# A change to a kernel

A Trainium2 kernel in raw Bass. Each change is traced through the code before it is run; then its result is given, and at the end why.

## The inputs

From the reference program:

~~~python
kernel_name = 'mk_xattn_ffn_d4_seqx_r8_9ba4a2'
~~~

The reference program's inputs, by name, type and shape:

~~~text
x: float32 [4, 256, 128]
ctx_768: float32 [4, 1601, 96]
mask_BxS_bf1: bool [4, 256]
mask_BxS2_bf1: bool [4, 1601]
mask_BxS_bk0: bool [4, 256]
L0_xattn_Wq: float32 [128, 128]
L0_xattn_Wk: float32 [96, 128]
L0_xattn_Wv: float32 [96, 128]
L0_xattn_W_film_in: float32 [128, 256]
L0_xattn_b_film_in: float32 [256]
L0_xattn_W_film_out: float32 [128, 256]
L0_xattn_b_film_out: float32 [256]
L0_xattn_g_norm_in: float32 [128]
L0_xattn_b_norm_in: float32 [128]
L0_xattn_g_norm_out: float32 [128]
L0_xattn_b_norm_out: float32 [128]
L0_xattn_g_ffn: float32 [128]
L0_xattn_b_ffn: float32 [128]
L0_xattn_W1: float32 [128, 512]
L0_xattn_b1: float32 [512]
L0_xattn_W2: float32 [512, 128]
L0_xattn_b2: float32 [128]
L0_xattn_log_dt: float32 [128]
L0_xattn_A_re: float32 [128, 64]
L0_xattn_A_im: float32 [128, 64]
L0_xattn_C_re: float32 [128, 64]
L0_xattn_C_im: float32 [128, 64]
L0_xattn_D_skip: float32 [128]
L0_xattn_mod_gate: float32 []
L0_ffn_Wq: float32 [128, 128]
L0_ffn_bq: float32 [128]
L0_ffn_Wk: float32 [128, 128]
L0_ffn_bk: float32 [128]
L0_ffn_Wv: float32 [128, 128]
L0_ffn_bv: float32 [128]
L0_ffn_Wo: float32 [128, 128]
L0_ffn_bo: float32 [128]
L0_ffn_router_w: float32 [128, 1]
L0_ffn_router_b: float32 [1]
L0_ffn_W1: float32 [4, 128, 512]
L0_ffn_b1: float32 [4, 512]
L0_ffn_W2: float32 [4, 512, 128]
L0_ffn_b2: float32 [4, 128]
L0_ffn_ln1_g: float32 [128]
L0_ffn_ln1_b: float32 [128]
L0_ffn_ln2_g: float32 [128]
L0_ffn_ln2_b: float32 [128]
L1_xattn_prompt: float32 [1, 64, 128]
L1_xattn_w_prompt: float32 [128, 96]
L1_xattn_w_img: float32 [128, 96]
L1_xattn_w_q: float32 [128, 512]
L1_xattn_w_k: float32 [96, 512]
L1_xattn_w_v: float32 [96, 512]
L1_xattn_w_out: float32 [512, 128]
L1_xattn_b_out: float32 [128]
L1_ffn_shared_w1: float32 [512, 128]
L1_ffn_shared_b1: float32 [512]
L1_ffn_shared_w2: float32 [128, 512]
L1_ffn_shared_b2: float32 [128]
L1_ffn_router_w: float32 [8, 128]
L1_ffn_router_b: float32 [8]
L1_ffn_spec_w1: float32 [8, 512, 128]
L1_ffn_spec_b1: float32 [8, 512]
L1_ffn_spec_w2: float32 [8, 128, 512]
L1_ffn_spec_b2: float32 [8, 128]
L2_xattn_Wq: float32 [128, 128]
L2_xattn_Wkv: float32 [256, 96]
L2_ffn_gate_w: float32 [128, 8]
L2_ffn_gate_b: float32 [8]
L2_ffn_w1: float32 [8, 128, 128]
L2_ffn_b1: float32 [8, 128]
L2_ffn_w2: float32 [8, 128, 128]
L2_ffn_b2: float32 [8, 128]
L2_ffn_w3: float32 [8, 128, 128]
L2_ffn_b3: float32 [8, 128]
L3_xattn_Wq: float32 [128, 128]
L3_xattn_Wk: float32 [128, 96]
L3_xattn_Wv: float32 [128, 96]
L3_xattn_Wo: float32 [128, 128]
L3_ffn_Wg: float32 [128, 8]
L3_ffn_Ws1: float32 [128, 256]
L3_ffn_Ws3: float32 [128, 256]
L3_ffn_Ws2: float32 [256, 128]
L3_ffn_We1: float32 [8, 128, 256]
L3_ffn_We3: float32 [8, 128, 256]
L3_ffn_We2: float32 [8, 256, 128]
~~~

## The kernel

This version passes the check below. Parts that the changes do not touch are left out, as marked.

~~~python
from contextlib import ExitStack
import concourse.bass as bass
from concourse import mybir
F32 = mybir.dt.float32
BF16 = mybir.dt.bfloat16
I32 = mybir.dt.int32
U32 = mybir.dt.uint32
ALU = mybir.AluOpType
ACT = mybir.ActivationFunctionType
AX = mybir.AxisListType
P = 128
B, T, D = 4, 256, 128
NT = T // P
S2, DC = 1601, 96
CT = (S2 + P - 1) // P
LAST = S2 - (CT - 1) * P
CH = 401
S2P = 4 * CH
EPS = 1e-5
TOPK, H0, DH0 = 32, 4, 32
H16, DH16 = 16, 8
NPR = 64
# ... lines 23 to 25 left out
MARK = -3.0e38
MASKED = 1.0e30
RND = 12582912.0
RING = 3
def tile_rows(i, n):
    return min(P, n - i * P)
# ... lines 32 to 39 left out
NCOL = _at
ROWB = {n: i for i, n in enumerate(("g_norm_out", "b_norm_out", "ln1_g", "ln1_b", "ln2_g", "ln2_b"))}
# ... lines 42 to 46 left out
def build(nc, dram):
    with ExitStack() as ctx:
        build_in(nc, dram, ctx)
def build_in(nc, dram, ctx):
    def sb(name, shape, dt=F32):
        return ctx.enter_context(nc.sbuf_tensor(name, shape, dt))
    signal = {}
    def s(name):
        if name not in signal:
            signal[name] = ctx.enter_context(nc.semaphore(name))
        return signal[name]
    def lasting(name):
        return ctx.enter_context(nc.semaphore(name))
# ... lines 60 to 74 left out
    wide = ctx.enter_context(nc.psum_tensor("wide", [P, 4, 512], F32))
    ring = ctx.enter_context(nc.psum_tensor("ring", [P, RING, 512], F32))
    acc = ctx.enter_context(nc.psum_tensor("acc", [P, 512], F32))
    books = {"a": ([], {}), "b": ([], {})}
    now = ["a"]
    def put(pe, name, reader):
        order, number = books[now[0]]
        n = len(order)
        if n >= RING:
            before, count = order[n - RING]
            pe.wait_ge(s("ring_read_" + before), count)
        order.append((reader, 1 + sum(r == reader for r, _ in order)))
        number[name] = n
        return ring[:, n % RING, :]
    def full(e, name):
        number = books[now[0]][1]
        e.wait_ge(s("ring_full"), number[name] + 1)
        return ring[:, number[name] % RING, :]
    def made(e, name):
        order, number = books[now[0]]
        reader, count = order[number[name]]
        e.wait_ge(s("ring_read_" + reader), count)
    def filled(e, name):
        e.wait_ge(s("ring_full"), books[now[0]][1][name] + 1)
# ... lines 99 to 108 left out
    def col(name, i=0, rows=slice(0, P)):
        return cols[rows, COLS[name][0] + i:COLS[name][0] + i + 1]
    def add_row(pe, out, name, n, a=0, rows=P):
        r = ROW1[name]
        pick = w["ident"][0:len(ROW1), r:r + 1].to_broadcast([len(ROW1), rows])
        pe.matmul(out, pick, row1[:, a:a + n], start=True, stop=False)
# ... lines 115 to 118 left out
    KF = sb("KF", [P, 4, P])
    X = sb("X", [P, NT, D])
    XN = sb("XN", [P, NT, D])
    XG = sb("XG", [P, NT, D])
    XNT = sb("XNT", [P, T])
# ... lines 124 to 129 left out
    H = H2[:, 0]
    XS = sb("XS", [P, B, NT, D])
    arena = sb("arena", [P, 18450])
    def carve(at, shape, dt=F32, rows=P):
# ... lines 134 to 147 left out
    def norm_vector(dve, u, src, dst=None):
        dst = XN if dst is None else dst
        for t in range(NT):
            dve.bn_stats(bn6[:, t, :], src[:, t, :]).then_inc(s("norm_stats"), 1)
        dve.wait_ge(s("norm_stats"), NT * (u + 1))
        for t in range(NT):
            dve.bn_aggr(mv[:, t, :], bn6[:, t, :]).then_inc(s("norm_var"), 1)
        dve.wait_ge(s("norm_var"), NT * (u + 1))
        dve.wait_ge(s("norm_rstd"), u + 1)
        for t in range(NT):
            dve.tensor_scalar(dst[:, t, :], src[:, t, :], mv[:, t, 0:1], rstd[:, t:t + 1],
                              ALU.subtract, ALU.mult).then_inc(s("normed"), 1)
    def norm_gpsimd(pool, u):
        pool.wait_ge(s("norm_var"), NT * (u + 1))
        pool.tensor_scalar(veps[:], mv[:, :, 1], EPS, None, ALU.add).then_inc(s("norm_eps"), 1)
        pool.wait_ge(s("norm_eps"), u + 1)
        pool.tensor_tensor(rstd[:], veps[:], neg_half[:], ALU.pow).then_inc(s("norm_rstd"), 1)
    def turn_tensor(pe, name, src, reader):
        bank = put(pe, name, reader)
        for t in range(NT):
            mm = pe.transpose(bank[:, t * P:(t + 1) * P], src[:, t, :], w["ident"][:])
        mm.then_inc(s("ring_full"), 1)
    def norm_tensor(pe, u, src=None):
        pe.wait_ge(s("normed"), NT * (u + 1))
        turn_tensor(pe, ("norm", u), XN if src is None else src, "act")
    def norm_scalar(act, u, dst, affine=None):
        bank = full(act, ("norm", u))
        scale, bias = (col(affine[0]), col(affine[1])) if affine else (1.0, 0.0)
        act.activation(dst, bank[:, 0:T], ACT.Identity, scale=scale, bias=bias).then_inc(s("ring_read_act"), 1)
    def affine_vector(dve, u, g, b, dst, plus=None):
        dve.wait_ge(s("normed"), NT * (u + 1))
        G = rowb[:, ROWB[g], :].unsqueeze(1).to_broadcast([P, NT, D])
# ... lines 180 to 191 left out
    at = 0
    s4_angle, at = carve(at, [16, P])
    s4_round, at = carve(at, [16, P])
    s4_amp2, at = carve(at, [16, P])
    s4_V, at = carve(at, [16, P])
    s4_U, at = carve(at, [16, P])
    s4_amp, at = carve(at, [16, P])
# ... lines 199 to 204 left out
    s4_K, _ = carve(at, [16, P], rows=16)
    KL = XG
    k_dram = nc.dram_tensor("scan_kernel", (16, 16, P), F32, kind="Internal").ap()
# ... lines 208 to 228 left out
        def link(ins):
            done[0] += 1
            ins.then_inc(setup_dve, 1)
            dve.wait_ge(setup_dve, done[0])
# ... lines 233 to 246 left out
        def fraction(out, turns, k, shift):
            link(dve.tensor_scalar(s4["u1"], turns, k, shift, ALU.mult, ALU.add))
            link(dve.tensor_scalar(s4["u2"], s4["u1"], RND, RND, ALU.add, ALU.subtract))
            sub(out, s4["u1"], s4["u2"])
# ... lines 251 to 258 left out
        for out, step, shift in ((s4_V, 1, col("sin_turn")), (s4_U, 16, col("amp_turn")), (s4_angle, 16, col("amp_turn2"))):
# ... lines 260 to 303 left out
    SMALL, AMPS = 6, 32
    SINES = SMALL + AMPS + 3
    def setup_scalar(act):
        done = [0]
        def link(ins):
            done[0] += 1
            ins.then_inc(setup_act, 1)
            act.wait_ge(setup_act, done[0])
        TURN = 6.283185
# ... lines 313 to 316 left out
        for step, amp in ((1, s4_amp), (16, s4_amp2)):
# ... lines 318 to 327 left out
        for c in range(4):
            act.activation(s4_K[:, :, 32 * c:32 * c + 32],
                           wide[0:16, c, :].rearrange("p (d b) -> p b d", b=16), ACT.Copy).then_inc(setup_act, 1)
        act.wait_ge(setup_pe, 2)
        act.activation(ctxT[:, S2:S2 + NPR], ring[0:DC, 0, 0:NPR], ACT.Copy).then_inc(setup_act, 1)
        act.wait_ge(setup_pe, 3)
        act.activation(KF[:], acc[:].rearrange("p (a b) -> p a b", a=4), ACT.Copy).then_inc(setup_act, 1)
        act.wait_ge(setup_act, SINES + 4 + 2)
    def setup_tensor(pe):
# ... lines 337 to 350 left out
    at = 0
    KT, at = carve(at, [S2P])
    QM, at = carve(at, [H0, T])
    W0, at = carve(at, [2, S2P])
    E0, at = carve(at, [2, S2P])
    A0, at = carve(at, [NT, S2P])
    AT, at = carve(at, [CT, P])
    at = H0 * T + S2P
    FS, at = carve(at, [4, T])
    at = H0 * T + 3 * S2P
    CC, at = carve(at, [T], rows=DC)
    C0, at = carve(at, [T])
    XF, at = carve(at, [NT, D])
    Y, at = carve(at, [4, D])
    prod, at = carve(at, [4, 2 * D])
    YT, at = carve(at, [T])
    assert at <= H0 * T + 5 * S2P
    XT = sb("XT", [P, NT, D])
# ... lines 369 to 386 left out
    def context_in(sp, b):
        sp.dma_start(ctxT[:, 0:S2], dram["ctxT"][bass.ds(b, 1)].rearrange("o p n -> p (o n)")).then_inc(ctx_in, 16)
    def vision_mask_in(sp, b):
        sp.dma_start(vmask_int[:], dram["vmask"][bass.ds(b, 1)].rearrange("o p n -> p (o n)")).then_inc(mask_in, 16)
    def context_tm_in(sp, b):
        whole = dram["ctx"][bass.ds(b, 1), 0:(CT - 1) * P, :].rearrange("o (c p) d -> p (o c) d", p=P)
        sp.dma_start(ctx_tm[:, 0:CT - 1, :], whole).then_inc(ctx_tm_in, 16)
        rest = dram["ctx"][bass.ds(b, 1), (CT - 1) * P:S2, :].rearrange("o p d -> p (o d)")
        sp.dma_start(ctx_tm[0:LAST, CT - 1, :], rest).then_inc(ctx_tm_in, 16)
    def l0x_tensor(pe, N, b):
# ... lines 397 to 404 left out
        bank = put(pe, "l0x_q", "act")
        pe.matmul(bank[:, 0:T], w["l0x_Wq"][:], XNT[:], start=True, stop=True).then_inc(s("ring_full"), 1)
        made(pe, "l0x_q")
        pe.wait_ge(s("vmask"), 1)
        def scores(t, h):
            n = t * H0 + h
            if n:
                pe.wait_ge(s("top_marked"), n)
                pe.wait_ge(s("l0x_exp"), n)
            for c in range(4):
                k = slice(c * CH, (c + 1) * CH)
                pe.matmul(wide[:, c, 0:CH], ones_bf[:], vmask_bf[:, k], start=True, stop=False)
                mm = pe.matmul(wide[:, c, 0:CH], QM[:, h, t * P:(t + 1) * P], KT[:, k], start=False, stop=True)
            mm.then_inc(s("top_scores"), 1)
# ... lines 419 to 472 left out
    def turn_back(pe, name, src, reader):
        bank = put(pe, name, reader)
        for t in range(NT):
            mm = pe.transpose(bank[:, t * P:(t + 1) * P], src[:, t * P:(t + 1) * P], w["ident"][:])
        mm.then_inc(s("ring_full"), 1)
    def up_tensor(pe, name, W1, k=4):
        for i in range(2):
            bank = put(pe, (name, i), "act")
            for j in range(2):
                m = 2 * i + j
                mm = pe.matmul(bank[:, j * T:(j + 1) * T], W1[:, m * P:(m + 1) * P], XNT[:], start=True, stop=True)
            mm.then_inc(s("ring_full"), 1)
    def up_scalar(act, name, dst, func, bias):
        for i in range(2):
            bank = full(act, (name, i))
            for j in range(2):
                m = 2 * i + j
                ins = act.activation(dst[:, m, :], bank[:, j * T:(j + 1) * T], func, bias=col(bias[0], bias[1] + m))
            ins.then_inc(s("ring_read_act"), 1)
    def down_tensor(pe, name, bias, W2, k=4, src=None):
        src = H if src is None else src
        bank = put(pe, name, "dve")
        for t in range(NT):
            o = bank[:, t * P:(t + 1) * P]
            if bias:
                add_row(pe, o, bias, P)
            for m in range(k):
                mm = pe.matmul(o, src[:, m, t * P:(t + 1) * P], W2[:, m, :], start=m == 0 and not bias, stop=m == k - 1)
        mm.then_inc(s("ring_full"), 1)
    def l0x_scalar(act, N, b):
        for c in range(4):
            bank = full(act, ("l0x_k", c))
            act.activation(KT[:, c * CH:(c + 1) * CH], bank[:, 0:CH], ACT.Copy).then_inc(s("ring_read_act"), 1)
        norm_scalar(act, 0, XNT[:])
        norm_scalar(act, 1, XNT1[:], ("g_norm_in", "b_norm_in"))
        act.wait_ge(mask_in, 16 * b)
        act.activation(vmask_bf[:, 0:S2], vmask_int[:], ACT.Copy, scale=MASKED, bias=-MASKED).then_inc(s("vmask"), 1)
        bank = full(act, "l0x_q")
        for h in range(H0):
            ins = act.activation(QM[:, h, :], bank[:, 0:T], ACT.Copy, scale=col("head4", h))
        ins.then_inc(s("ring_read_act"), 1)
        def exps(n):
            act.wait_ge(s("top_neg"), n + 1)
            act.wait_ge(s("top_marked"), n + 1)
            if n >= 2:
                act.wait_ge(s("shared"), n - 1)
            act.activation(as4(E0[:, n % 2, :]), scores0, ACT.Exp, bias=neg_max[:, n % 2:n % 2 + 1]).then_inc(s("l0x_exp"), 1)
        def sums(n):
            act.wait_ge(s("top_done"), n + 1)
            if n:
                act.wait_ge(s("top_sum"), n)
            if n >= 2:
                act.wait_ge(s("top_rec"), n - 1)
            act.activation(top_e[:], top[:, n % 2, :], ACT.Exp, bias=neg_max[:, n % 2:n % 2 + 1],
                           accum_out=zsum[:, n % 2:n % 2 + 1]).then_inc(s("top_sum"), 1)
        def mean(t):
            for g0 in range(0, CT, 4):
                bank = full(act, ("l0x_mean", t, g0))
                k, n = (4, P) if g0 + 4 <= CT else (CT - g0, LAST)
                act.activation(AT[0:n, g0:g0 + k, :], bank[0:n, 0:k * P].rearrange("p (k n) -> p k n", k=k),
                               ACT.Copy).then_inc(s("ring_read_act"), 1)
        for n in range(n_top):
            exps(n)
            if n:
                act.wait_ge(s("kept"), n)
                act.wait_ge(s("top_rec"), n)
                i = (n - 1) % 2
                act.activation(E0[:, i, :], E0[:, i, :], ACT.Copy, scale=share[:, i:i + 1]).then_inc(s("scaled"), 1)
            if n == H0 + 1:
                mean(0)
            sums(n)
        mean(1)
        act.wait_ge(s("l0x_mixed"), 2)
        act.activation(CC, acc[0:DC, 0:T], ACT.Copy).then_inc(s("l0x_cc"), 1)
        bank = full(act, "l0x_c")
        act.activation(C0, bank[:, 0:T], ACT.Copy).then_inc(s("ring_read_act"), 1)
        for i in range(2):
            bank = full(act, ("film", i))
# ... lines 551 to 554 left out
        bank = full(act, "xf")
        act.activation(XF.rearrange("p t d -> p (t d)"), bank[:, 0:T], ACT.Copy).then_inc(s("ring_read_act"), 1)
        norm_scalar(act, 2, XNT[:], ("g_ffn", "b_ffn"))
        up_scalar(act, "l0x_h", H, ACT.Gelu, ("l0x_b1", 0))
# ... lines 559 to 577 left out
    def l0x_vector(dve, N, b):
# ... lines 579 to 583 left out
        steps = [0]
        def step(ins):
            steps[0] += 1
            ins.then_inc(s("top_step"), 1)
            dve.wait_ge(s("top_step"), steps[0])
        def recip(n):
            dve.wait_ge(s("top_sum"), n + 1)
            dve.reciprocal(zrec[:, n % 2:n % 2 + 1], zsum[:, n % 2:n % 2 + 1]).then_inc(s("top_z"), 1)
            dve.wait_ge(s("top_z"), n + 1)
            if n >= 2:
                dve.wait_ge(s("scaled"), n - 1)
            dve.tensor_tensor(share[:, n % 2:n % 2 + 1], zrec[:, n % 2:n % 2 + 1], tmask[:, n // H0:n // H0 + 1],
                              ALU.mult).then_inc(s("top_rec"), 1)
# ... lines 597 to 662 left out
    at = 0
    KS, at = carve(at, [3, 1602], BF16)
    KS2, at = carve(at, [2, 1602], BF16)
    QA, at = carve(at, [H16, T], BF16)
    QB, at = carve(at, [H16, T], BF16)
    VA, at = carve(at, [2 * CT, 4, 32])
    PT, at = carve(at, [4, 2 * T])
    qf, at = carve(at, [4, T])
    qr, at = carve(at, [4, T])
    q1, at = carve(at, [4, T], BF16)
    q2, at = carve(at, [4, T], BF16)
    q3, at = carve(at, [4, T], BF16)
    qa, at = carve(at, [4, T], BF16)
    KR, at = carve(at, [2, CH])
    mx = sb("mx", [P, 2, 2 * 4, 2])
    nm = sb("nm", [P, 2 * 4])
    nm_hi = sb("nm_hi", [P, 2 * 4], BF16)
    nm2 = sb("nm2", [P, 2, 8])
    OT = sb("OT", [P, T])
    orec = sb("orec", [P, 2, 4])
    AO = sb("AO", [P, NT, D])
    AOT = OT
    def plan16(nk):
        tiles = (nk + P - 1) // P
        step = nk // 4
        chunks = [(step * c, step if c < 3 else nk - 3 * step) for c in range(4)] if nk > T else [(0, nk)]
        halves = 2 if nk > T else 1
        keys = lambda g: [("k", g, c) for c in range(len(chunks))]
        maxima = lambda g: [("m", g, t, j, h) for j in range(4) for t in range(NT) for h in range(halves)]
        early = keys(0)[:2] if nk > T else []
        steps = early + [("in", 0), ("q", 0), ("q", 1)] + keys(0)[len(early):]
        steps += [("w", 0), ("v", 0), ("b", 0)] + keys(1) + maxima(0) + [("n", 0)]
        for g in range(4):
            main = [("s", g, k, p) for k in range(tiles) for p in range(2)]
            side = [("o", g - 1)] if g else []
            if g < 3:
                side += [("w", g + 1), ("v", g + 1)] + maxima(g + 1) + [("n", g + 1)]
            if g < 2:
                side += keys(g + 2)
            room = max(1, len(main) - 2)
            for i, unit in enumerate(main):
                steps.append(unit)
                if i >= 1:
                    take = -(-len(side) // max(1, room - i))
                    steps += side[:take]
                    side = side[take:]
            steps += side + [("e", g)]
        steps.append(("o", 3))
        return steps, tiles, chunks, halves
    by_head = lambda v: v.rearrange("p (g j) t -> p g j t", g=4)
    def counts():
        return dict(use=0, keys=0, m=0, s=0, n=0, kr=0, g=0, sum=0)
    def heads16_tensor(pe, a, N):
        steps, tiles, chunks, halves = plan16(a["nk"])
        rows, src, name = a["rows"], a["src"], a["name"]
        late = []
        def values_product():
            g, k, n = late.pop(0)
            r = tile_rows(k, a["nk"])
            made(pe, (name, "s", g, k, 1))
            if k == 0:
                if N["g"]:
                    pe.wait_ge(s("ot16"), N["g"])
                N["g"] += 1
            for j in range(4):
                mm = pe.matmul(acc[32 * j:32 * j + 32, 0:T], VA[0:r, (g % 2) * CT + k, j, :],
                               PT[0:r, (n + j // 2) % 4, (j % 2) * T:(j % 2 + 1) * T], start=k == 0, stop=k == tiles - 1)
            mm.then_inc(s("pv16"), 1)
        for step in steps:
            kind, g = step[0], step[1]
            if kind == "in":
                a["enter"](pe)
            elif kind == "q":
                bank = put(pe, (name,) + step, "dve")
                for i in range(2):
                    mm = pe.matmul(bank[:, i * T:(i + 1) * T], a["Wq"][:, 2 * g + i, :], XNT[:], start=True, stop=True)
                mm.then_inc(s("ring_full"), 1)
            elif kind == "k":
                at, n = chunks[step[2]]
                bank = put(pe, (name,) + step, "dve")
                pe.matmul(bank[:, 0:n], a["Wk"][:, g, :], src[0:rows, at:at + n], start=True, stop=True).then_inc(s("ring_full"), 1)
# ... lines 744 to 752 left out
            elif kind == "m":
                _, g, t, j, h = step
                if j == 0 and t == 0 and h == 0:
                    pe.wait_ge(s("ks16"), N["kr"] + len(chunks) * (g + 1))
                    pe.wait_ge(s("qa16"), 4 * (N["use"] + 1))
                if N["m"] >= 2:
                    pe.wait_ge(s("max16"), N["m"] - 1)
                for c in range(len(chunks) // halves):
                    at, n = chunks[2 * h + c][0], chunks[-1][1]
                    mm = pe.matmul(wide[:, 2 * (N["m"] % 2) + c, 0:n], QA[:, 4 * g + j, t * P:(t + 1) * P],
                                   KS[:, g % 3, at:at + n], start=True, stop=True)
                mm.then_inc(s("scores16"), 1)
                N["m"] += 1
# ... lines 766 to 772 left out
            elif kind == "s":
                _, g, k, p = step
                if k == 0 and p == 0:
                    made(pe, (name, "n", g))
                    pe.wait_ge(s("ones16"), 4 * N["use"] + g + 1)
# ... lines 778 to 780 left out
                pair = slice(4 * g + 2 * p, 4 * g + 2 * p + 2)
                pe.matmul(bank[0:r, :], KS[:, g % 3, tile], QA[:, pair, :], start=True, stop=False)
                mm = pe.matmul(bank[0:r, :], KS2[:, g % 2, tile], QB[:, pair, :], start=False, stop=True)
                mm.then_inc(s("ring_full"), 1)
                if p == 1:
                    late.append((g, k, N["s"] - 1))
                    if len(late) > 1:
                        values_product()
                N["s"] += 1
            elif kind == "e":
                while late:
                    values_product()
            elif kind == "o":
                pe.wait_ge(s("ot16"), 4 * N["use"] + g + 1)
                bank = put(pe, (name,) + step, "dve")
                for t in range(NT):
                    mm = pe.transpose(bank[:, t * P:(t + 1) * P], OT[:, t * P:(t + 1) * P], w["ident"][:])
                mm.then_inc(s("ring_full"), 1)
        N["use"] += 1
        N["kr"] += 4 * len(chunks)
    def heads16_scalar(act, a, N):
        steps, tiles, chunks, halves = plan16(a["nk"])
        name = a["name"]
        late = []
        for step in steps:
            kind, g = step[0], step[1]
            if kind == "in":
                norm_scalar(act, a["norm"], XNT[:])
            elif kind == "b":
                act.wait_ge(s("qparts16"), 6 * (N["use"] + 1))
                for j in range(4):
                    act.activation(by_head(QB)[:, :, j, :], q2, ACT.Copy, scale=col("quad_rest", j)).then_inc(s("qb16"), 1)
            elif kind == "k":
                at, n = chunks[step[2]]
                bank = full(act, (name,) + step)
                bias = col(a["bk"], g) if a["bk"] else 0.0
                act.activation(KS[:, g % 3, at:at + n], bank[:, 0:n], ACT.Identity, bias=bias).then_inc(s("hi16"), 1)
            elif kind == "v":
                bank = full(act, (name,) + step)
                if step[1] == 0:
                    act.wait_ge(s("va16"), N["use"] + 1)
                for k0, k1 in ([(0, tiles - 1), (tiles - 1, tiles)] if a["nk"] % P else [(0, tiles)]):
                    r = tile_rows(k1 - 1, a["nk"])
                    ins = act.activation(VA[0:r, (g % 2) * CT + k0:(g % 2) * CT + k1, :, 0:DH16],
                                         bank[0:r, k0 * 32:k1 * 32].rearrange("p (k h d) -> p k h d", h=4, d=DH16),
                                         ACT.Copy)
                ins.then_inc(s("ring_read_act"), 1)
            elif kind == "n":
                bank = full(act, (name,) + step)
                if g == 0:
                    act.wait_ge(s("qb16"), 4 * (N["use"] + 1))
                for j in range(4):
                    ins = act.activation(QB[0:8, 4 * g + j, :], bank[0:8, 0:T], ACT.Copy, scale=col("head8", j, slice(0, 8)))
                ins.then_inc(s("ring_read_act"), 1)
            elif kind == "s":
                _, g, k, p = step
                r = tile_rows(k, a["nk"])
                bank = full(act, (name,) + step)
                if N["s"] >= 4:
                    act.wait_ge(s("pv16"), N["s"] // 2 - 1)
                act.activation(PT[0:r, N["s"] % 4, :], bank[0:r, :], ACT.Exp).then_inc(s("ring_read_act"), 1)
                N["s"] += 1
            elif kind == "e":
                act.wait_ge(s("pv16"), N["s"] // 2)
                if N["g"]:
                    filled(act, a["last_o"] if g == 0 else (name, "o", g - 1))
                act.activation(OT[:], acc[:, 0:T], ACT.Copy).then_inc(s("ot16"), 1)
                N["g"] += 1
            if late:
                _, gk, c = late.pop()
                at, n = chunks[c]
                made(act, (name, "k", gk, c))
                act.activation(KS[64:128, gk % 3, at:at + n], KR[64:128, N["kr"] % 2, 0:n], ACT.Copy).then_inc(s("mid16"), 1)
                N["kr"] += 1
            if kind == "k":
                late.append(step)
        N["use"] += 1
    def heads16_vector(dve, a, N):
        steps, tiles, chunks, halves = plan16(a["nk"])
        name = a["name"]
        for step in steps:
            kind, g = step[0], step[1]
            if kind == "q":
                bank = full(dve, (name,) + step)
                for i in range(2):
                    bias = col(a["bq"], 2 * g + i) if a["bq"] else 0.0
                    ins = dve.tensor_scalar(qf[:, 2 * g + i, :], bank[:, i * T:(i + 1) * T], bias, a["scale"],
                                            ALU.add, ALU.mult)
                ins.then_inc(s("ring_read_dve"), 1)
                if g == 0:
                    continue
                made(dve, (name,) + step)
                flat = lambda v: v.rearrange("p a b -> p (a b)")
                q_step = [6 * N["use"]]
                def link(ins):
                    q_step[0] += 1
                    ins.then_inc(s("qparts16"), 1)
                    dve.wait_ge(s("qparts16"), q_step[0])
# ... lines 879 to 886 left out
            elif kind == "k":
                at, n = chunks[step[2]]
                bank = full(dve, (name,) + step)
                dve.wait_ge(s("hi16"), N["kr"] + 1)
                if N["kr"] >= 2:
                    dve.wait_ge(s("ks16"), N["kr"] - 1)
                bias = col(a["bk"], g, slice(64, 128)) if a["bk"] else 0.0
                dve.scalar_tensor_tensor(KR[64:128, N["kr"] % 2, 0:n], bank[64:128, 0:n], bias,
                                         KS[64:128, g % 3, at:at + n], ALU.add, ALU.subtract).then_inc(s("ring_read_dve"), 1)
                N["kr"] += 1
            elif kind == "w":
                dve.wait_ge(s("ks16"), N["keys"] + len(chunks) * (g + 1))
                if g >= 2:
                    filled(dve, (name, "s", g - 2, tiles - 1, 1))
                dve.tensor_scalar(KS2[:, g % 2, 0:a["nk"]], KS[:, g % 3, 0:a["nk"]], col("not_term0"), col("term0"),
                                  ALU.mult, ALU.add).then_inc(s("ones16"), 1)
            elif kind == "m":
                _, g, t, j, h = step
                n = chunks[-1][1]
                dve.wait_ge(s("scores16"), N["m"] + 1)
                if j == 0 and t == 0 and h == 0 and N["g"]:
                    dve.wait_ge(s("nm16"), 2 * N["g"])
                k = N["m"] % 2
                if halves == 2:
                    dve.tensor_reduce(mx[:, g % 2, 4 * t + j, h:h + 1], wide[:, 2 * k:2 * k + 2, 0:n], AX.XY,
                                      ALU.max).then_inc(s("max16"), 1)
                else:
                    dve.tensor_reduce(mx[:, g % 2, 4 * t + j, 0:1], wide[:, 2 * k, 0:n], AX.X, ALU.max).then_inc(s("max16"), 1)
                N["m"] += 1
            elif kind == "n":
                dve.wait_ge(s("max16"), N["m"])
                if halves == 2:
                    dve.tensor_reduce(nm[:], mx[:, g % 2], AX.X, ALU.max, negate=True).then_inc(s("neg16"), 1)
                else:
                    dve.tensor_scalar(nm[:], mx[:, g % 2, :, 0], -1.0, None, ALU.mult).then_inc(s("neg16"), 1)
                N["g"] += 1
# ... lines 923 to 936 left out
    def heads16_gpsimd(pool, a, N):
        steps, tiles, chunks, halves = plan16(a["nk"])
        name = a["name"]
        norm_gpsimd(pool, a["norm"])
        if a["after"]:
            pool.wait_ge(s(a["after"][0]), a["after"][1])
        pool.memset(VA[:], 1.0).then_inc(s("va16"), 1)
        for step in steps:
            kind, g = step[0], step[1]
            if kind == "k":
                at, n = chunks[step[2]]
                pool.wait_ge(s("va16"), N["use"] + 1)
                if N["g"]:
                    pool.wait_ge(s("nm16"), 2 * N["g"])
                pool.wait_ge(s("mid16"), N["kr"] + 1)
                pool.tensor_tensor(KS[96:128, g % 3, at:at + n], KR[96:128, N["kr"] % 2, 0:n],
                                   KS[96:128, g % 3, at:at + n], ALU.subtract).then_inc(s("ks16"), 1)
                N["kr"] += 1
            elif kind == "n":
                pool.wait_ge(s("ks16"), N["kr"])
                pool.wait_ge(s("neg16"), N["g"] + 1)
                if N["g"]:
# ... lines 959 to 966 left out
    SLOTS = 4
    ER = sb("ER", [P, SLOTS, 1024])
    comb = sb("comb", [P, NT, 9])
    FA = sb("FA", [P, NT, D])
    rk = sb("rk", [P, 6, NT])
    AFF = {"l0f": (0, 4), "l1f": (4, 9), "l3f": (0, 9)}
    def experts_sync(sp, name):
        first, count = AFF[name]
        width = dram[name + "_E"].shape[2]
        for e in range(count):
            i = first + e
            if i >= SLOTS:
                filled(sp, ("expert_y", i - SLOTS))
            sp.dma_start(ER[:, i % SLOTS, 0:width], dram[name + "_E"][e]).then_inc(s(f"expert_in{i % SLOTS}"), 16)
    def experts_tensor(pe, name):
        first, count = AFF[name]
        def up(e):
            i = first + e
            pe.wait_ge(s(f"expert_in{i % SLOTS}"), 16 * (i // SLOTS + 1))
            up_tensor(pe, ("expert_h", i), ER[:, i % SLOTS, 0:512])
        def down(e):
            i = first + e
            made(pe, (("expert_h", i), 1))
            W2 = ER[:, i % SLOTS, 512:1024].rearrange("p (m n) -> p m n", m=4)
            down_tensor(pe, ("expert_y", i), f"{name}_b2_{e}", W2, src=H2[:, i % 2])
# ... lines 992 to 996 left out
    def experts_scalar(act, name, func):
        first, count = AFF[name]
        for e in range(count):
            i = first + e
            up_scalar(act, ("expert_h", i), H2[:, i % 2], func, (name + "_b1", 4 * e))
# ... lines 1002 to 1024 left out
    def l0f_enter(pe):
        norm_tensor(pe, 4, XT)
        made(pe, ("norm", 4))
    def l0f_tensor(pe, N):
# ... lines 1029 to 1040 left out
        for t in range(NT):
            add_row(pe, bank[:, t:t + 1], "small", 1)
            mm = pe.matmul(bank[:, t:t + 1], XNT[:, t * P:(t + 1) * P], w["l0f_router"][:], start=False, stop=True)
        mm.then_inc(s("ring_full"), 1)
        experts_tensor(pe, "l0f")
    def l0f_scalar(act, N):
        heads16_scalar(act, L0F, N)
        bank = full(act, "l0f_aot")
        act.activation(AOT[:], bank[:, 0:T], ACT.Copy).then_inc(s("ring_read_act"), 1)
        norm_scalar(act, 5, XNT[:], ("ln1_g", "ln1_b"))
        experts_scalar(act, "l0f", ACT.Relu)
    def l0f_gpsimd(pool, N):
        heads16_gpsimd(pool, L0F, N)
        norm_gpsimd(pool, 5)
        norm_gpsimd(pool, 6)
# ... lines 1056 to 1065 left out
        def link(ins):
            base[0] += 1
            ins.then_inc(s("route"), 1)
            dve.wait_ge(s("route"), base[0])
# ... lines 1070 to 1087 left out
    at = 0
    K1, at = carve(at, [2, N1])
    K1b, at = carve(at, [2, N1 + 1], BF16)
    V1, at = carve(at, [2 * CT1, P])
    Q1m, at = carve(at, [H1, T])
    Q1b, at = carve(at, [H1, T], BF16)
    PT1, at = carve(at, [4, 2 * T])
    S1, at = carve(at, [2, 2 * T])
    O1T, at = carve(at, [4, T])
    z1, at = carve(at, [T])
    LAG = 2
    mx1 = sb("mx1", [P, 2, 2 * 2, 2])
    nm1 = sb("nm1", [P, 2 * 2])
    nm1_hi = sb("nm1_hi", [P, 2 * 2], BF16)
    nm1_2 = sb("nm1_2", [P, 2, 4])
    nm1T = sb("nm1T", [4, 2, T], BF16)
    ones_f = sb("ones_f", [P, DH1])
    chunks1 = [(481 * c, min(481, N1 - 481 * c)) for c in range(4)]
    HP = H1 // 2
    def plan8():
        prepare = lambda m: [("k", m, c) for c in range(4)] + [("v", m, c) for c in range(4)]
        maxima = lambda m: [("m", m, i, t, h) for i in range(2) for t in range(NT) for h in range(2)]
        steps = [("i", 0)] + [("q", m) for m in range(HP)] + prepare(0) + maxima(0) + [("n", 0)]
        for m in range(HP):
            main = [("s", m, k) for k in range(CT1)]
            side = prepare(m + 1) + maxima(m + 1) + [("n", m + 1)] if m < HP - 1 else []
            for i, unit in enumerate(main):
                steps.append(unit)
                if m and i == LAG + 1:
                    steps.append(("z", m - 1))
                take = -(-len(side) // max(1, len(main) - 1 - i))
                steps += side[:take]
                side = side[take:]
            steps += side + [("e", m)]
        return steps + [("z", HP - 1)]
    def l1x_tensor(pe, N):
        norm_tensor(pe, 7)
        made(pe, ("norm", 7))
        late, n_max = [], 0
        def values_product():
            m, k = late.pop(0)
            r = tile_rows(k, N1)
            made(pe, ("l1x", "s", m, k))
            if k == 0 and m:
                pe.wait_ge(s("o1"), m)
            n = m * CT1 + k
            for i in range(2):
                half = slice(i * DH1, (i + 1) * DH1)
                mm = pe.matmul(acc[half, 0:T], V1[0:r, (m % 2) * CT1 + k, half], PT1[0:r, n % 4, i * T:(i + 1) * T],
                               start=k == 0, stop=k == CT1 - 1)
            mm.then_inc(s("pv1"), 1)
        for step in plan8():
            kind, m = step[0], step[1]
            if kind == "i":
                bank = put(pe, ("l1x",) + step, "act")
                pe.matmul(bank[0:DC, 0:T], w["l1x_w_img"][:], XNT[:], start=True, stop=True).then_inc(s("ring_full"), 1)
            elif kind == "q":
                bank = put(pe, ("l1x",) + step, "act")
                pe.matmul(bank[:, 0:T], w["l1x_w_q"][:, m * P:(m + 1) * P], XNT[:], start=True, stop=True).then_inc(s("ring_full"), 1)
            elif kind == "k":
                if m == 0 and step[2] == 0:
                    made(pe, ("l1x", "i", 0))
                a, n = chunks1[step[2]]
                bank = put(pe, ("l1x",) + step, "act")
                pe.matmul(bank[:, 0:n], w["l1x_w_k"][:, m * P:(m + 1) * P], ctxT[:, a:a + n],
                          start=True, stop=True).then_inc(s("ring_full"), 1)
            elif kind == "v":
                bank = put(pe, ("l1x",) + step, "act")
                for k in range(4 * step[2], 4 * step[2] + 4):
                    r = tile_rows(k, N1)
                    mm = pe.matmul(bank[0:r, (k % 4) * P:(k % 4 + 1) * P], ctxT[:, k * P:k * P + r],
                                   w["l1x_w_v"][:, m * P:(m + 1) * P], start=True, stop=True)
                mm.then_inc(s("ring_full"), 1)
            elif kind == "m":
                _, m, i, t, h = step
                if (i, t, h) == (0, 0, 0):
                    made(pe, ("l1x", "k", m, 3))
                    pe.wait_ge(s("q1b"), 1)
                if n_max >= 2:
# ... lines 1167 to 1179 left out
            elif kind == "s":
# ... lines 1181 to 1187 left out
                pe.matmul(bank[0:r, :], K1[:, m % 2, k * P:k * P + r], Q1m[:, 2 * m:2 * m + 2, :],
                          start=False, stop=True).then_inc(s("ring_full"), 1)
                late.append((m, k))
                if len(late) > LAG:
                    values_product()
            elif kind == "e":
                while late:
                    values_product()
            elif kind == "z":
                pe.wait_ge(s("summed1"), (m + 1) * CT1)
                bank = put(pe, ("l1x",) + step, "dve")
                for i in range(2):
                    mm = pe.matmul(bank[i * DH1:(i + 1) * DH1, 0:T], ones_f[:], S1[:, m % 2, i * T:(i + 1) * T],
                                   start=True, stop=True)
                mm.then_inc(s("ring_full"), 1)
        pe.wait_ge(s("o1_whole"), HP)
        down_tensor(pe, "l1x_y", "b_out", w["l1x_w_out"], src=O1T)
    def l1x_scalar(act, N):
        norm_scalar(act, 7, XNT[:])
        n = 0
        for step in plan8():
            kind, m = step[0], step[1]
            if kind in "mz":
                continue
            if kind == "e":
                act.wait_ge(s("pv1"), CT1 * (m + 1))
                act.activation(O1T[:, m, :], acc[:, 0:T], ACT.Copy).then_inc(s("o1"), 1)
                continue
            bank = full(act, ("l1x",) + step)
            if kind == "i":
                act.activation(ctxT[:, S2 + NPR:N1], bank[0:DC, 0:T], ACT.Copy).then_inc(s("ring_read_act"), 1)
            elif kind == "q":
                for i in range(2):
                    ins = act.activation(Q1m[:, 2 * m + i, :], bank[:, 0:T], ACT.Copy, scale=col("half", i))
                ins.then_inc(s("ring_read_act"), 1)
            elif kind == "k":
                a, k = chunks1[step[2]]
                act.activation(K1[:, m % 2, a:a + k], bank[:, 0:k], ACT.Copy)
                act.activation(K1b[:, m % 2, a:a + k], bank[:, 0:k], ACT.Copy).then_inc(s("ring_read_act"), 1)
            elif kind == "v":
                at = (m % 2) * CT1 + 4 * step[2]
                for k0, k1, r in ([(0, 4, P)] if step[2] < 3 else [(0, 3, P), (3, 4, tile_rows(CT1 - 1, N1))]):
                    ins = act.activation(V1[0:r, at + k0:at + k1, :],
                                         bank[0:r, k0 * P:k1 * P].rearrange("p (k d) -> p k d", d=P), ACT.Copy)
                ins.then_inc(s("ring_read_act"), 1)
            elif kind == "n":
                act.activation(nm1T[:, m % 2, :], bank[0:4, 0:T], ACT.Copy).then_inc(s("ring_read_act"), 1)
            elif kind == "s":
                r = tile_rows(step[2], N1)
                if n >= 4:
                    act.wait_ge(s("pv1"), n - 3)
                    act.wait_ge(s("summed1"), n - 3)
                act.activation(PT1[0:r, n % 4, :], bank[0:r, :], ACT.Exp).then_inc(s("ring_read_act"), 1)
                n += 1
    def l1x_gpsimd(pool, N):
        norm_gpsimd(pool, 7)
        n = 0
        for step in plan8():
            kind, m = step[0], step[1]
            if kind == "s":
# ... lines 1248 to 1251 left out
                if step[2] == 0:
                    if m >= 2:
                        filled(pool, ("l1x", "z", m - 2))
                    ins = pool.tensor_copy(S1[:, m % 2, :], PT1[:, n % 4, :])
                else:
                    ins = pool.tensor_tensor(S1[0:r, m % 2, :], S1[0:r, m % 2, :], PT1[0:r, n % 4, :], ALU.add)
                ins.then_inc(s("summed1"), 1)
# ... lines 1259 to 1268 left out
    def l1x_vector(dve, N):
        norm_vector(dve, 7, X)
        n_max = 0
        for step in plan8():
            kind, m = step[0], step[1]
            if kind == "q" and m == HP - 1:
                made(dve, ("l1x",) + step)
                dve.tensor_copy(Q1b.rearrange("p a b -> p (a b)"), Q1m.rearrange("p a b -> p (a b)")).then_inc(s("q1b"), 1)
# ... lines 1277 to 1309 left out
    def chain(e, name, start=0):
        done = [start]
        def link(ins):
            done[0] += 1
            ins.then_inc(s(name), 1)
            e.wait_ge(s(name), done[0])
        return link
    def best_two(dve, link):
        for t in range(NT):
            link(dve.max(best8[:, t, :], lg[:, t, :]))
            link(dve.max_index(idx8[:, t, :], best8[:, t, :], lg[:, t, :]))
        link(dve.tensor_copy(idxf[:], idx8[:, :, 0:2]))
        for t in range(NT):
            link(dve.tensor_scalar(ind[:, t, :], w["iota8"][:], idxf[:, t, 0:1], None, ALU.is_equal))
            link(dve.scalar_tensor_tensor(ind[:, t, :], w["iota8"][:], idxf[:, t, 1:2], ind[:, t, :],
                                          ALU.is_equal, ALU.add))
    def logits_tensor(pe, name, W, bias_at, reader="dve"):
        bank = put(pe, name, reader)
        for t in range(NT):
            o = bank[:, 8 * t:8 * t + 8]
            if bias_at is not None:
                add_row(pe, o, "small", 8, bias_at)
            mm = pe.matmul(o, XNT[:, t * P:(t + 1) * P], W[:], start=bias_at is None, stop=True)
        mm.then_inc(s("ring_full"), 1)
    def l1f_tensor(pe, N):
        norm_tensor(pe, 8)
        made(pe, ("norm", 8))
        logits_tensor(pe, "l1f_lg", w["l1f_router"], 8)
        experts_tensor(pe, "l1f")
    def l1f_scalar(act, N):
        norm_scalar(act, 8, XNT[:])
        act.wait_ge(s("l1f_max"), 1)
        for t in range(NT):
            act.activation(le[:, t, :], lg[:, t, :], ACT.Exp, bias=nmax[:, t:t + 1]).then_inc(s("l1f_exp"), 1)
        experts_scalar(act, "l1f", ACT.Gelu_apprx_tanh)
    def l1f_gpsimd(pool, N):
        norm_gpsimd(pool, 8)
# ... lines 1347 to 1369 left out
    def l2x_enter(pe):
        pe.wait_ge(s("masked"), 2)
        turn_tensor(pe, ("norm", 9), XN, "act")
        made(pe, ("norm", 9))
    def l2x_tensor(pe, N):
        heads16_tensor(pe, L2X, N)
    def l2x_scalar(act, N):
        heads16_scalar(act, L2X, N)
    def l2x_gpsimd(pool, N):
        heads16_gpsimd(pool, L2X, N)
    def l2x_vector(dve, N, b):
        norm_vector(dve, 9, X, XG)
        dve.tensor_copy(pmask[:], pmask_int[:, bass.ds(b, 1)].rearrange("p o t -> p (o t)")).then_inc(s("pmask"), 1)
        dve.wait_ge(s("pmask"), 1)
        dve.wait_ge(s("normed"), NT * 10)
        for t in range(NT):
            dve.tensor_scalar(XN[:, t, :], XG[:, t, :], pmask[:, t:t + 1], None, ALU.mult).then_inc(s("masked"), 1)
        heads16_vector(dve, L2X, N)
        made(dve, ("l2x", "o", 3))
        dve.tensor_tensor(X[:], X[:], AO[:], ALU.add).then_inc(s("x_l2x"), 1)
        dve.wait_ge(s("x_l2x"), 1)
    at = 0
    HA, at = carve(at, [8, T])
    HB, at = carve(at, [8, T])
    YE, at = carve(at, [8, NT * D])
    GL, at = carve(at, [T], rows=8)
    GE, at = carve(at, [T], rows=8)
# ... lines 1397 to 1399 left out
    WT = sb("WT", [P, NT, 8])
    INDT = sb("INDT", [8, B, T])
    VACC = sb("VACC", [P, 8])
    def l2f_tensor(pe, N):
        norm_tensor(pe, 10)
        made(pe, ("norm", 10))
        bank = put(pe, "l2f_lg", "act")
        pe.matmul(bank[0:8, 0:T], w["l2f_gate"][:], XNT[:], start=True, stop=True).then_inc(s("ring_full"), 1)
        for e in range(0, 8, 2):
            bank = put(pe, ("l2f_1", e), "act")
# ... lines 1410 to 1442 left out
    def l2f_scalar(act, N, b):
# ... lines 1444 to 1457 left out
        bank = full(act, "l2f_ind")
        act.activation(INDT[:, bass.ds(b, 1), :].rearrange("p o t -> p (o t)"), bank[0:8, 0:T], ACT.Copy).then_inc(s("ring_read_act"), 1)
    def l2f_gpsimd(pool, N):
        norm_gpsimd(pool, 10)
# ... lines 1462 to 1483 left out
    IT = sb("IT", [8, T])
    def l3x_enter(pe):
        norm_tensor(pe, 0)
        made(pe, ("norm", 0))
# ... lines 1488 to 1505 left out
    def l3_scalar(act, N, b):
        act.activation(IT[:], INDT[:, bass.ds(b, 1), :].rearrange("p o t -> p (o t)"), ACT.Copy).then_inc(s("indT"), 1)
        bank = full(act, "v8")
        act.activation(V8[:], bank[0:8, 0:P], ACT.Copy).then_inc(s("ring_read_act"), 1)
        heads16_scalar(act, L3X, N)
        bank = full(act, "l3x_aot")
        act.activation(AOT[:], bank[:, 0:T], ACT.Copy).then_inc(s("ring_read_act"), 1)
    def l3_gpsimd(pool, N):
        heads16_gpsimd(pool, L3X, N)
    def l3_vector(dve, N, b):
        bank = full(dve, "l2f_out")
        dve.tensor_tensor(X[:], XS[:, bass.ds(b, 1)].rearrange("p o t d -> p (o t) d"),
                          bank[:, 0:T].rearrange("p (t d) -> p t d", t=NT), ALU.add).then_inc(s("ring_read_dve"), 1)
        made(dve, "l2f_out")
        norm_vector(dve, 0, X)
        heads16_vector(dve, L3X, N)
        bank = full(dve, "l3x_wo")
        flat = lambda v: v[:].rearrange("p t d -> p (t d)")
        dve.tensor_tensor(flat(X), flat(X), bank[:, 0:T], ALU.add).then_inc(s("ring_read_dve"), 1)
        made(dve, "l3x_wo")
# ... lines 1526 to 1531 left out
        def up(e):
            pe.wait_ge(s(f"expert_in{e % SLOTS}"), 16 * (e // SLOTS + 1))
            for part, reader in ((0, "act"), (1, "dve")):
                bank = put(pe, ("l3f_up", e, part), reader)
                for m in range(2):
                    a = part * T + m * P
                    mm = pe.matmul(bank[:, m * T:(m + 1) * T], ER[:, e % SLOTS, a:a + P], XNT[:], start=True, stop=True)
                mm.then_inc(s("ring_full"), 1)
        def down(e):
            made(pe, ("l3f_up", e, 1))
            W2 = ER[:, e % SLOTS, 512:768].rearrange("p (m n) -> p m n", m=2)
            down_tensor(pe, ("expert_y", e), None, W2, k=2, src=H2[:, e % 2])
# ... lines 1544 to 1548 left out
    def l3f_scalar(act, N):
        norm_scalar(act, 1, XNT[:])
        bank = full(act, "l3f_lg")
        act.activation(le[:].rearrange("p t d -> p (t d)"), bank[:, 0:16], ACT.Exp, scale=-1.0).then_inc(s("ring_read_act"), 1)
        for e in range(AFF["l3f"][1]):
            bank = full(act, ("l3f_up", e, 0))
            if e >= 2:
                made(act, ("l3f_up", e - 2, 1))
            act.activation(G3[:, e % 2].rearrange("p m t -> p (m t)"), bank, ACT.Silu).then_inc(s("ring_read_act"), 1)
    def l3f_gpsimd(pool, N):
        norm_gpsimd(pool, 1)
# ... lines 1560 to 1600 left out
    def leave(e, b, clears=False):
        e.sem_inc(pass_done, 1)
        if clears:
            e.wait_ge(pass_done, 5 * b)
            e.sem_inc(pass_cleared, 1)
            for sem in list(signal.values()):
                e.sem_clear(sem)
            e.sem_inc(pass_cleared, 1)
        e.wait_ge(pass_cleared, 2 * b)
        e.sem_inc(pass_left, 1)
    @block.tensor
    def _(pe):
        setup_tensor(pe)
        now[0] = "a"
        with pe.Fori(1, B + 1) as b:
            N = counts()
# ... lines 1617 to 1624 left out
        with pe.Fori(B + 1, 2 * B + 1) as b:
            N = counts()
# ... lines 1627 to 1659 left out
    def _(act):
        setup_scalar(act)
        now[0] = "a"
        with act.Fori(1, B + 1) as b:
            N = counts()
# ... lines 1665 to 1672 left out
        with act.Fori(B + 1, 2 * B + 1) as b:
            N = counts()
# ... lines 1675 to 1678 left out
    def _(pool):
        now[0] = "a"
        with pool.Fori(1, B + 1) as b:
            N = counts()
# ... lines 1683 to 1690 left out
        with pool.Fori(B + 1, 2 * B + 1) as b:
            N = counts()
# ... lines 1693 to 1696 left out
    def _(dve):
        setup_vector(dve)
        now[0] = "a"
        with dve.Fori(1, B + 1) as b:
            N = counts()
# ... lines 1702 to 1709 left out
        with dve.Fori(B + 1, 2 * B + 1) as b:
            N = counts()
# ... lines 1712 to 1714 left out
def _constants(np):
# ... lines 1716 to 1726 left out
    iota8 = np.tile(np.arange(8.0), (128, 1))
# ... lines 1728 to 1732 left out
def _columns(np, w):
    p = np.arange(128)
    quad = lambda v: np.stack([np.tile(v[32 * g:32 * g + 32], 4) for g in range(4)], 1)
# ... lines 1736 to 1778 left out
def _quadrants(np, wt):
    return np.stack([np.tile(wt[:, 32 * g:32 * g + 32], (1, 4)) for g in range(4)], 1)
# ... lines 1781 to 1836 left out
def kernel(**inputs):
    import numpy as np
    import concourse.bacc as bacc
    from concourse.bass_utils import run_bass_kernel_spmd as run
    nc = bacc.Bacc("TRN2", target_bir_lowering=False, num_devices=1)
    arrays = {k: np.ascontiguousarray(v) for k, v in _layout(np, {k: np.asarray(v) for k, v in inputs.items()}).items()}
    dram = {k: nc.dram_tensor("in_" + k, a.shape, mybir.dt.from_np(a.dtype), kind="ExternalInput").ap()
            for k, a in arrays.items()}
    dram["out"] = nc.dram_tensor("out_x", (4, 2, 128, 128), F32, kind="ExternalOutput").ap()
    build(nc, dram)
    r = run(nc, [{"in_" + k: a for k, a in arrays.items()}], core_ids=[0])
    return r.results[0]["out_x"].reshape(4, 256, 128)
~~~

## The check

Each version is built for the chip and then run in the instruction-level simulator with its race detector on. The run must end, and the outputs must be finite and agree with the reference within bounds. A version can fail by a data race, a semaphore race, a deadlock, NaN or inf, wrong values, a read of memory that it has not written, or a refusal by the build. The simulator fills memory that was never written with NaN and refuses most reads of bytes that still belong to an earlier tile. The race detector takes semaphore waits and drains, with what follows from them, as order. Queue order serves between TensorE's matmuls and transposes, except in the row-tile case below; on another engine it does not order a compute instruction's write after an earlier compute instruction's read, whatever the distance. It also counts as data races, when nothing orders them, two engines on one PSUM bank and 32-partition quadrant, reads included; two matmuls from different row tiles of one tiling mode into one bank and quadrant; and two Pool instructions in which different Q7 cores both read or both write the same 16 partitions, the cores being counted from each operand's start partition. A wait on an engine's compute instruction covers its earlier compute instructions. Most reads of SBUF or PSUM bytes last written under another tensor's name are refused, padding included.

## Change 1, to the kernel above

~~~diff
--- before.py
+++ after.py
@@ -696,9 +696,8 @@
             main = [("s", g, k, p) for k in range(tiles) for p in range(2)]
             side = [("o", g - 1)] if g else []
             if g < 3:
-                side += [("w", g + 1), ("v", g + 1)] + maxima(g + 1) + [("n", g + 1)]
-            if g < 2:
-                side += keys(g + 2)
+                after = keys(g + 2) if g < 2 else [("pause", g)] * 4
+                side += [("w", g + 1), ("v", g + 1)] + maxima(g + 1) + after[:2] + [("n", g + 1)] + after[2:]
             room = max(1, len(main) - 2)
             for i, unit in enumerate(main):
                 steps.append(unit)
@@ -1107,10 +1106,13 @@
     def plan8():
         prepare = lambda m: [("k", m, c) for c in range(4)] + [("v", m, c) for c in range(4)]
         maxima = lambda m: [("m", m, i, t, h) for i in range(2) for t in range(NT) for h in range(2)]
-        steps = [("i", 0)] + [("q", m) for m in range(HP)] + prepare(0) + maxima(0) + [("n", 0)]
+        early = [(kind, 0, c) for kind in "kv" for c in range(3)]
+        steps = early + [("in", 0), ("i", 0)] + [("q", m) for m in range(HP)] + [("k", 0, 3), ("v", 0, 3)]
+        steps += maxima(0) + [("n", 0)]
         for m in range(HP):
             main = [("s", m, k) for k in range(CT1)]
-            side = prepare(m + 1) + maxima(m + 1) + [("n", m + 1)] if m < HP - 1 else []
+            pause = [("pause", m)] * 2
+            side = prepare(m + 1) + maxima(m + 1) + pause + [("n", m + 1)] + pause if m < HP - 1 else []
             for i, unit in enumerate(main):
                 steps.append(unit)
                 if m and i == LAG + 1:
@@ -1121,8 +1123,6 @@
             steps += side + [("e", m)]
         return steps + [("z", HP - 1)]
     def l1x_tensor(pe, N):
-        norm_tensor(pe, 7)
-        made(pe, ("norm", 7))
         late, n_max = [], 0
         def values_product():
             m, k = late.pop(0)
@@ -1138,14 +1138,17 @@
             mm.then_inc(s("pv1"), 1)
         for step in plan8():
             kind, m = step[0], step[1]
-            if kind == "i":
+            if kind == "in":
+                norm_tensor(pe, 7)
+                made(pe, ("norm", 7))
+            elif kind == "i":
                 bank = put(pe, ("l1x",) + step, "act")
                 pe.matmul(bank[0:DC, 0:T], w["l1x_w_img"][:], XNT[:], start=True, stop=True).then_inc(s("ring_full"), 1)
             elif kind == "q":
                 bank = put(pe, ("l1x",) + step, "act")
                 pe.matmul(bank[:, 0:T], w["l1x_w_q"][:, m * P:(m + 1) * P], XNT[:], start=True, stop=True).then_inc(s("ring_full"), 1)
             elif kind == "k":
-                if m == 0 and step[2] == 0:
+                if step[1:] == (0, 3):
                     made(pe, ("l1x", "i", 0))
                 a, n = chunks1[step[2]]
                 bank = put(pe, ("l1x",) + step, "act")
@@ -1203,11 +1206,13 @@
         pe.wait_ge(s("o1_whole"), HP)
         down_tensor(pe, "l1x_y", "b_out", w["l1x_w_out"], src=O1T)
     def l1x_scalar(act, N):
-        norm_scalar(act, 7, XNT[:])
         n = 0
         for step in plan8():
             kind, m = step[0], step[1]
-            if kind in "mz":
+            if kind in ("m", "z", "pause"):
+                continue
+            if kind == "in":
+                norm_scalar(act, 7, XNT[:])
                 continue
             if kind == "e":
                 act.wait_ge(s("pv1"), CT1 * (m + 1))
~~~

### Trace

1. The hunks in order.
 - plan16: keys(g+2) move from behind `("n", g + 1)`. The first two go between the maxima and n, the rest follow n; at g == 2 four `("pause", g)` fill the places. It touches the ring order, KS, KR, `hi16`, `mid16`, `ks16`, `nm16`, `max16`.
 - plan8: six k/v chunks go to the front, then `("in", 0)`, `("i", 0)`, the q steps and the last chunks; pauses surround n.
 - l1x_tensor: norm 7 moves into the "in" step, and the wait on "i" moves to `step[1:] == (0, 3)`.
 - l1x_scalar: norm 7 moves into "in", and the skip test becomes a tuple.

2. What the new kinds do in heads16. In heads16_tensor, heads16_scalar and heads16_vector the printed arms are if/elif on kind, so "pause" matches none of them and does nothing. In the scalar loop the trailing `if late:` block still runs on a pause. The ring order stays common, since every engine walks the same list.

3. KS slots when keys(g+2) run earlier. The slot is (g+2)%3, the one that g-1 used. ACT writes it after `full(act, (name,) + step)`, which needs `ring_full` from a PE matmul issued after every product of g-1; PE matmuls complete in program order. The slot for g-1 is no longer in use by then. KS2 for g-1 was made by DVE before the s products of g-1. That closes.

4. Pool instructions around n. A Pool k works on `KS[96:128...]`, which is on cores counted from its start partition, so n's whole-tile work has to be ordered with it. Before n: `pool.wait_ge(s("ks16"), N["kr"])` covers all keys placed before it, the two moved ones included. After n: the k arm waits `nm16 >= 2 * N["g"]`. With the new order N["g"] is one smaller at the first two keys, and those keys stand before that n, so the count fits. No Pool race arises, but that `ks16` wait now reaches farther; its producers have to be followed.

5. Who feeds `ks16` for a moved key? The Pool k waits `mid16 >= N["kr"] + 1`. ACT increments `mid16` in the `if late:` block, and the key enters late only at the foot of its own step: `if kind == "k": late.append(step)`. So the KR copy for a key is issued after ACT has finished the *next* step of the list. Question: what if the next step is n(g+1)? ACT's n arm begins `bank = full(act, (name,) + step)`, so it blocks until PE has filled n's bank. Whether k and n are neighbours depends on the interleave.

6. Long case, nk = 1601: tiles = 13, main = 26, room = 24, halves 2, 16 maxima.
 - g=0: side = 2 + 16 + 2 + 1 + 2 = 23. At i=1, take = ceil(23/23) = 1; at i=2, ceil(22/22) = 1; and so on to i=23. Each side unit has an s unit before it.
 - So k(2,1) is followed by an s unit, in which ACT drains late, before n(1).
 - g=1: side = 24; i=1 takes ceil(24/23) = 2 (o and w), then 22 remain over 22 and each trip takes 1. Separated again.
 - g=2: 1 + 2 + 16 + 2 + 1 + 2 = 24, the same pace, with pauses in the keys' places.
 In this case the order holds: ACT's s step waits only on an s bank of group g, whose PE work needs nothing from n(g+1).

7. Short case, nk <= T. The code has this branch: `if nk > T else [(0, nk)]`, `halves = 2 if nk > T else 1`, and `early = keys(0)[:2] if nk > T else []`. With nk = 256: tiles = 2, main = 4, room = max(1, 2) = 2, one chunk, 8 maxima.
 - g=0: after = keys(2) has one element, so after[:2] is that key and after[2:] is empty. side = w(1), v(1), eight m, k(2,0), n(1): 12 units.
 - i=0: s(0,0,0), with nothing taken. i=1: room - i = 1, take = ceil(12/1) = 12. All of side goes out in one run.
 - So k(2,0) is immediately followed by n(1), with no unit between.
 Before the change the run ended n(1), k(2,0), followed by a main s unit; n's `ks16` wait then covered only keys 0 and 1, whose late copies had been drained in later steps.

8. Following that run with real counts, first use of a short call with zero-based key counts.
 - ACT at k(2,0): writes KS, increments `hi16` to 3. late is empty (keys 0 and 1 drained earlier), then late = [k(2,0)].
 - DVE at k(2,0): waits `hi16 >= 3` and `ks16 >= 1`, both met; writes KR and frees the ring bank.
 - ACT at n(1): `full` waits for PE's n(1).
 - Pool at k(2,0): waits `mid16 >= 3`; it is 2. Pool stops here, before it reaches n(1), which itself asks for `ks16 >= 3`.
 - `mid16` 3 comes only from ACT's late block after n(1).
 - PE at n(1) has to transpose the negated maxima; its arm and the rest of Pool's n arm are left out. Pool's n waits `neg16`, and `nm16` (two per n, waited on by Pool's k arm and by DVE before it reuses the maxima) fits a Pool product from nm to nm_hi and nm2. So PE's n(1) depends on Pool's n(1).
 The cycle: ACT n -> PE n -> Pool n -> Pool k -> ACT late copy -> ACT n. Nothing on another engine breaks it.

9. Is the short case used? The definitions of L0F, L2X and L3X are left out, so nk is not printed. The halves == 1 arms in the vector code, `AX.X` and the `-1.0` multiply, exist for it, and L0F is a block with its own ln1/ln2 and enter step on norm 4, in the shape of self-attention over T = 256 tokens. The early list is suppressed for this branch because keys there need "in" first. Very probably L0F takes it.

10. l1x early keys. k chunks 0..2 read ctxT columns below 3*481 = 1443; v chunks 0..2 read below 12*128 = 1536. Chunk 3 reads to N1 and waits `made(pe, ("l1x", "i", 0))`; v(0,3) follows it on the PE queue. Closed.

11. K1 and V1 in the arena are now written before norm 7. ACT reaches them after its expert work of l0f, whose up matmuls follow the attention's last readers through the residual and norm. H2, ER and FA lie outside the arena on the printed lines. No fault shows.

12. l1x late copies: l1x_scalar has no late block, so pauses are idle there; the scalar skip tuple names "pause", and "in" is handled before `full`. The vector and Pool arms for the new kinds are partly left out, and their printed kinds do not match "in".

13. Weighing. The riskiest thing is n directly behind a key whose KR copy ACT defers past n. With nk > T the s unit separates them; with nk = 256 a single trip takes all 12 units and the wait closes on itself, on every schedule, in the first pass before l1x begins. What remains open is the left-out nk and the left-out n arm. The forecast is a hang in the short-attention call.

Verdict before the run: it deadlocks (chance of passing: 12 in 100).

### Result

The version deadlocked.

~~~text
DeadlockException: Deadlock detected!
simulate(): machine quiescent with 17 timeline(s) still parked — deadlock:
  core 0 I-3838: parked on SemWait { wait: SyncWait { sync_type: semaphore, id: 115, ant_name: Some("ring_full"), wait_mode: sem_ge_imm, wait_value: Some(70), wait_reg: None }, receive_overhead_ns: 0 }
  core 0 I-4147: parked on SemWait { wait: SyncWait { sync_type: semaphore, id: 115, ant_name: Some("ring_full"), wait_mode: sem_ge_imm, wait_value: Some(38), wait_reg: None }, receive_overhead_ns: 8 }
  core 0 I-497: parked on SemWait { wait: SyncWait { sync_type: semaphore, id: 133, ant_name: Some("nm16"), wait_mode: sem_ge_imm, wait_value: Some(4), wait_reg: None }, receive_overhead_ns: 12 }
  core 0 I-5735: parked on SemWait { wait: SyncWait { sync_type: semaphore, id: 162, ant_name: Some("mid16"), wait_mode: sem_ge_imm, wait_value: Some(3), wait_reg: None }, receive_overhead_ns: 35 }
[cut]
~~~

## Trying a fix

Steps 5, 7 and 8 already found it. The `mid16` wait for 3 is Pool's k(2,0). `nm16` for 4 is likely PE in its left-out n(1) arm, `ring_full` for 38 likely ACT at n(1), 70 likely a later consumer; the list is cut. ACT needs one non-blocking step between key and n.

~~~diff
--- before.py
+++ after.py
@@ -698,5 +698,6 @@
             if g < 3:
                 after = keys(g + 2) if g < 2 else [("pause", g)] * 4
-                side += [("w", g + 1), ("v", g + 1)] + maxima(g + 1) + after[:2] + [("n", g + 1)] + after[2:]
+                side += [("w", g + 1), ("v", g + 1)] + maxima(g + 1) + after[:2]
+                side += [("pause", g), ("n", g + 1)] + after[2:]
             room = max(1, len(main) - 2)
             for i, unit in enumerate(main):
~~~

At the pause ACT's `if late:` block waits only for DVE's k(2,0), copies KR and raises `mid16` to 3, so Pool can finish the key and n(1) before ACT waits on n's bank. The same holds for k(3,0). With 13 tiles the sides become 24, 25 and 25 units, which still fit in room 24. The remaining risk is a second fault in the early l1x chunks or their left-out vector and Pool arms, which the hang came before. Chance of passing: 82 in 100.

The patched version passed the check.

The run confirms that the pause cures the fault; it was not run on a chip. It takes no line of the change back: n only stands one idle step later, and with 13 tiles some side units move. At 25 units two trips, i = 1 and i = 2, take two units each. No further place to mend shows. The early l1x chunks passed only together with the rest. The engines named for `nm16` and `ring_full` were guesses at left-out lines.

## Why change 1 failed

The rule is in the code: ACT issues the middle copy of a key only at the foot of the following step (`late.append(step)`, then `if late:`), so that step must not block on what the copy feeds. The passing kernel had n before `keys(g + 2)`, and a main s unit drained the late copy.

A chip would hang too: the Trainium skill's page "Debugging Trainium Hangs" lists unsatisfiable semaphore waits as a cause (not run on a chip).

The trace in hindsight. The forecast was right, by the real cause. Steps 5, 7 and 8 decided it; 12 units, `hi16` 3, `ks16` 1 and `mid16` 3 recount correctly.

Step 6 is false in "ACT's s step waits only on an s bank of group g": from the fifth s on it also waits `pv16` for `N["s"] // 2 - 1`. In the long case this changes nothing found, since PE's value products do not need n(g+1).

Step 8's dependence of PE on Pool's n rested on left-out lines; the parked `nm16 >= 4` fits it. Step 9 guessed the short call; the parked `mid16 >= 3` beside `nm16 >= 4` fits one chunk per group, not four. Steps 11 and 12 also lean on left-out lines; the run of the patched version showed no fault there.

To carry over. When a step list shared by several engines is reordered, look for work that one engine defers to the following step, and check for every size in use, the shortest included, whether that step blocks on what the deferred work feeds.
